# A change to a kernel

A Trainium2 kernel in raw Bass. Each change is traced through the code before it is run; then its result is given, and at the end why.

## The inputs

From the reference program:

~~~python
kernel_name = 'mk_macaron_d1_jaxref_r8_f661d2'
_drawn_inputs = setup_inputs
def setup_inputs(seed: int=0):
    np.random.seed(seed)
    _w = jnp.asarray
    def _L0_attn_setup():
        import jax, jax.numpy as jnp
        import numpy as np
        W_SEG = 256
        R = 4
        H = 16
        key = jax.random.key(seed)
        k0, k1, k2 = jax.random.split(key, 3)
        B, S, Hid = (2, 1024, 128)
        X = jax.random.normal(k0, (B, S, Hid), dtype=jnp.float32)
        Wq = jax.random.normal(k1, (Hid, Hid), dtype=jnp.float32) * 0.02
        bq = jnp.zeros((Hid,), jnp.float32)
        Wkv = jax.random.normal(k2, (Hid, 2 * Hid), dtype=jnp.float32) * 0.02
        bkv = jnp.zeros((2 * Hid,), jnp.float32)
        return {'X': X, 'Wq': Wq, 'bq': bq, 'Wkv': Wkv, 'bkv': bkv}
    _L0_attn_in = _L0_attn_setup()
    def _L0_ffn_setup():
        import jax, jax.numpy as jnp
        import numpy as np
        B, S, D, H, E = (4, 256, 128, 512, 8)
        key = jax.random.key(seed)
        ks = jax.random.split(key, 8)
        s_d = 1.0 / np.sqrt(D)
        s_h = 1.0 / np.sqrt(H)
        return {'x': jax.random.normal(ks[0], (B, S, D), dtype=jnp.float32), 'gate_w': jax.random.uniform(ks[1], (E, D), jnp.float32, -s_d, s_d), 'gate_b': jax.random.uniform(ks[2], (E,), jnp.float32, -s_d, s_d), 'w1': jax.random.uniform(ks[3], (E, H, D), jnp.float32, -s_d, s_d), 'b1': jax.random.uniform(ks[4], (E, H), jnp.float32, -s_d, s_d), 'w2': jax.random.uniform(ks[5], (E, D, H), jnp.float32, -s_h, s_h), 'b2': jax.random.uniform(ks[6], (E, D), jnp.float32, -s_h, s_h)}
    _L0_ffn_in = _L0_ffn_setup()
    _d = {'L0_attn_X': _L0_attn_in['X'], 'L0_attn_Wq': _L0_attn_in['Wq'], 'L0_attn_bq': _L0_attn_in['bq'], 'L0_attn_Wkv': _L0_attn_in['Wkv'], 'L0_attn_bkv': _L0_attn_in['bkv'], 'L0_ffn_gate_w': _L0_ffn_in['gate_w'], 'L0_ffn_gate_b': _L0_ffn_in['gate_b'], 'L0_ffn_w1': _L0_ffn_in['w1'], 'L0_ffn_b1': _L0_ffn_in['b1'], 'L0_ffn_w2': _L0_ffn_in['w2'], 'L0_ffn_b2': _L0_ffn_in['b2']}
    _x0 = _d['L0_attn_X']
    _d['L0_attn_X'] = jax.random.normal(jax.random.fold_in(jax.random.key(seed), 1), (32, 256, 128), dtype=_x0.dtype)
    del _x0
    return _d
def setup_inputs(seed=0):
    import zlib
    import numpy as np
    out = dict(_drawn_inputs(seed))
    spreads = {'L0_attn_bq': (0.0, 0.8), 'L0_attn_bkv': (0.0, 0.1)}
    factors = {'L0_attn_Wq': 8.0, 'L0_attn_Wkv': 2.919}
    for name, (base, spread) in spreads.items():
        noise = np.random.default_rng([zlib.crc32(name.encode()), seed]).standard_normal(out[name].shape)
        drawn = base * np.exp(spread * noise) if base else spread * noise
        out[name] = jnp.asarray(drawn.astype(out[name].dtype))
    for name, factor in factors.items():
        out[name] = (out[name] * factor).astype(out[name].dtype)
    return out
~~~

## The kernel

This version passes the check below. Parts that the changes do not touch are left out, as marked.

~~~python
from contextlib import ExitStack
import numpy as np
import concourse.bass as bass
from concourse import mybir
ALU = mybir.AluOpType
ACT = mybir.ActivationFunctionType
AX = mybir.AxisListType
ENGINE = mybir.EngineType
F32 = mybir.dt.float32
BF16 = mybir.dt.bfloat16
I32 = mybir.dt.int32
U32 = mybir.dt.uint32
P = 128
HEADS, HEAD_DIM, R = 16, 8, 4
CLASS_HEADS = HEADS // R
CLASS_CH = CLASS_HEADS * HEAD_DIM
ROWS = CLASS_HEADS // 2
PAIR = 2 * (HEAD_DIM + 1)
TOKENS_MAX = 8192
REGION = TOKENS_MAX // P + 1
SLOTS_MAX = 40
C_IDENT, C_TRI, C_IOTA, C_LOWER, C_HEAD, C_SLOT, C_REGION, C_EXPERT, C_END = (
# ... lines 23 to 36 left out
def macaron_kernel(nc, x, w_qkv, b_qkv, gate_w, gate_b, w1, b1, w2, b2, consts, out):
    TOKENS, D = x.shape
    E = gate_w.shape[1]
    HID = w1.shape[2]
    HC = HID // P
    CHUNKS = TOKENS // (P * R)
    TILES = TOKENS // P
    groups = {(0, 0): (0, 2), (0, 1): (2, 4), (0, 2): (6, 6), (0, 3): (12, 4),
              (1, 0): (0, 4), (1, 1): (4, 4), (1, 2): (8, 4), (1, 3): (12, 4)}
    phases = list(groups)
    phase_no = {k: i for i, k in enumerate(phases)}
    LAST = 3
    QUAD, QUADS = 4, 10
    RING = QUAD * QUADS
    WORK = TILES + E - 1
    SLOTS = -(-WORK // QUAD) * QUAD
    spans = {}
    for f in range(2):
        at = 0
# ... lines 56 to 61 left out
    def table_slots(k):
        return -(-spans[k][1] // QUAD) * QUAD - spans[k][0]
    W = D + 8
    C_MEAN, C_RSTD, C_TOKEN = D, D + 1, D + 7
    STATS = 6
    OUT_W = D + STATS
    NOBODY = 1 << 20
    PACK = HID + HC + D
    WEIGHT_SLOTS = 6
    HC_ACT = 3
    SEQ = P // 2
    EPS = 1e-5
    SCALE = float(1.0 / np.sqrt(HEAD_DIM))
    QKV = 3 * CLASS_CH
    TG_MAX = max(chunks for _, chunks in groups.values()) * R
    sorted_rows = nc.dram_tensor("sorted_rows", ((1 + E * REGION) * P, W), F32, kind="Internal").ap()
    sorted_tiles = sorted_rows.rearrange("(n p) w -> n p w", p=P)
    x1 = nc.dram_tensor("x1", (TOKENS, OUT_W), F32, kind="Internal").ap()
    x_chunks = x.rearrange("(c p r) d -> p c r d", p=P, r=R)
    x1_chunks = x1.rearrange("(c p r) d -> p c r d", p=P, r=R)
    norms = {**{("ffn0", at): chunks for (f, _), (at, chunks) in groups.items() if f == 0},
             ("attn", 0): 2, ("attn", 2): CHUNKS - 2,
             **{("ffn1", at): chunks for (f, _), (at, chunks) in groups.items() if f == 1}}
    norm_no = {step: i for i, step in enumerate(norms)}
    TN_MAX = max(norms.values()) * R
    STEPS = range(-3, CHUNKS + 2)
    stream = [("ffn0", c) for c in range(CHUNKS)]
    for j in STEPS:
        stream += [("attn", j + 3)] * (j + 3 < CHUNKS) + [("ffn1", j - 2)] * (0 <= j - 2)
    stream_no = {step: n for n, step in enumerate(stream)}
    def stream_bank(n):
        return n % 2 if stream[n][0] == "ffn0" else 0
# ... lines 94 to 100 left out
        for row, tile in zip(final, outs[ahead:ahead + len(final)]):
# ... lines 102 to 104 left out
    RANK_TILE = 14
    def number(f, i):
        return f * WORK + i
    def ring(f, i):
        return (f * SLOTS + i) % RING
    def quad_of(f, i):
        return (f * SLOTS + i) // QUAD % QUADS
# ... lines 112 to 119 left out
    with ExitStack() as ctx:
        def sb(name, shape, dt=F32):
            return ctx.enter_context(nc.sbuf_tensor(name, shape, dt))
        def sem(name):
            return ctx.enter_context(nc.semaphore(name))
        bank = [ctx.enter_context(nc.psum_tensor(f"bank{i}", [P, 512], F32)) for i in range(8)]
        cst = sb("cst", [P, C_END])
        ident = cst[:, C_IDENT:C_IDENT + P]
        expert_iota = cst[:, C_IOTA:C_IOTA + E]
# ... lines 129 to 141 left out
        wqkv_sb = sb("wqkv_sb", [P, R, QKV])
        bqkv_sb = sb("bqkv_sb", [P, R, QKV])
        gate_c = sb("gate_c", [P, E])
        wqkv_c = sb("wqkv_c", [P, R, QKV])
        x_sb = sb("x_sb", [P, CHUNKS * R, W])
        token_no = x_sb[:].bitcast(I32)[:, :, C_TOKEN]
        filler = sb("filler", [P, W])
# ... lines 149 to 151 left out
        rstd_a = sb("rstd_a", [P, CHUNKS * R])
# ... lines 153 to 158 left out
        std = sb("std", [P, TN_MAX])
        xc_T = sb("xc_T", [P, 2, R, P])
        raw = sb("raw", [P, TG_MAX, E])
        logits = sb("logits", [P, TG_MAX, E])
        top = sb("top", [P, TG_MAX])
        hit = sb("hit", [P, TG_MAX, E])
        first = sb("first", [P, TG_MAX])
# ... lines 166 to 174 left out
        before = sb("before", [P, E + 1])
# ... lines 176 to 194 left out
        V_SLOTS = 3
        qkv = sb("qkv", [P, R, QKV])
        qk = sb("qk", [P, 2, R, CLASS_CH])
        q_by_class = sb("q_by_class", [P, R, P])
        k_by_head = sb("k_by_head", [P, CLASS_HEADS, P])
        v_pairs = sb("v_pairs", [P, V_SLOTS, R, ROWS, 2, PAIR])
        row_max = sb("row_max", [P, R * CLASS_HEADS])
        probs = sb("probs", [P, 2, R, CLASS_HEADS * SEQ])
        probsT = sb("probsT", [P, R * ROWS, P])
        inv_sum = sb("inv_sum", [P, R * CLASS_HEADS])
        attended = sb("attended", [P, R * CLASS_HEADS, HEAD_DIM])
        consts_loaded, weights_loaded = sem("consts_loaded"), sem("weights_loaded")
        x_loaded = [sem(f"x_loaded{c}") for c in range(CHUNKS)]
        pack_loaded, w2_loaded = sem("pack_loaded"), sem("w2_loaded")
        average_made, eps_made = sem("average_made"), sem("eps_made")
        means_done, centred = sem("means_done"), sem("centred")
        numbered = sem("numbered")
        fillers_made, fillers_stored = sem("fillers_made"), sem("fillers_stored")
        blocks_cleared = sem("blocks_cleared")
        v_done = sem("v_done")
        var_ready, std_ready, rstd_ready = sem("var_ready"), sem("std_ready"), sem("rstd_ready")
        xc_done, xc_copied = sem("xc_done"), sem("xc_copied")
        logits_done, logits_taken = sem("logits_done"), sem("logits_taken")
        onehot_ready, ranks_done = sem("onehot_ready"), sem("ranks_done")
        routed, tabled = sem("routed"), sem("tabled")
# ... lines 220 to 227 left out
        qkv_done, qkv_scaled, qk_ready, v_ready = sem("qkv_done"), sem("qkv_scaled"), sem("qk_ready"), sem("v_ready")
        qkT_done, q_ready, k_ready = sem("qkT_done"), sem("q_ready"), sem("k_ready")
        scores_done, shifted, exp_done = sem("scores_done"), sem("shifted"), sem("exp_done")
        probsT_done, probsT_copied = sem("probsT_done"), sem("probsT_copied")
        ctx_done, ctx_used, x2_ready = sem("ctx_done"), sem("ctx_used"), sem("x2_ready")
        block = ctx.enter_context(nc.Block())
        def logits_bank(k):
            return 2 + k[1] % 2 if k[0] == 0 else 3
        def ranks_of(k):
            n = (groups[k][1] * R + 1) * E
            if k[0] == 0:
                return bank[6 + k[1] % 2][:, 0:n]
            if k[1] == LAST:
                return bank[7][:, 0:n]
            at = groups[k][1] * R * E
            return bank[3][:, at:at + n]
        def wait_landed(eng, q):
            for m in (q - 1, q):
                if m >= 0:
                    eng.wait_ge(landed[m % 2], 16 * (m // 2 + 1))
# ... lines 248 to 253 left out
        def _(sp):
# ... lines 255 to 257 left out
            sp.dma_start(w_pack[:, :, HID:HID + HC], b1.rearrange("p (e c) -> p e c", c=HC)).then_inc(pack_loaded, 16)
            sp.dma_start(w_pack[:, :, HID + HC:PACK], b2.partition_broadcast(P)).then_inc(pack_loaded, 16)
            sp.dma_start(w2_sb[:], w2).then_inc(w2_loaded, 16)
            sp.wait_ge(fillers_made, 2)
            sp.dma_start(sorted_tiles[0], filler[:]).then_inc(fillers_stored, 16)
            sp.wait_ge(fillers_stored, 16)
            sp.wait_ge(pack_loaded, 48)
# ... lines 265 to 316 left out
        def _(pool):
# ... lines 318 to 321 left out
            nc.gpsimd.memset(x_sb[:, :, D:C_TOKEN], 0.0).then_inc(numbered, 1)
            nc.gpsimd.memset(filler[:, 0:C_TOKEN], 0.0).then_inc(fillers_made, 1)
            nc.gpsimd.iota(filler_no, [[0, 1]], base=NOBODY, channel_multiplier=0).then_inc(fillers_made, 1)
            nc.gpsimd.memset(q_by_class[:], 0.0).then_inc(blocks_cleared, 1)
            nc.gpsimd.memset(v_pairs[:], 0.0).then_inc(blocks_cleared, 1)
            pool.wait_ge(blocks_cleared, 2)
            for h in range(2):
# ... lines 329 to 355 left out
        def _(act):
# ... lines 357 to 361 left out
            def deviation(step):
                act.wait_ge(var_ready, norm_no[step] + 1)
                n = norms[step] * R
                nc.scalar.activation(std[:, 0:n], var[:, 0:n], ACT.Sqrt, bias=eps[:]).then_inc(std_ready, 1)
            def copy_chunk(use, c):
                n = stream_no[use, c]
                act.wait_ge(xc_done, n + 1)
                nc.scalar.activation(xc_T[:, n % 2, :, :], bank[stream_bank(n)][:, :], ACT.Copy).then_inc(xc_copied, 1)
# ... lines 370 to 390 left out
            def attention_step(j):
                if 0 <= j + 2 < CHUNKS:
                    n = j + 2
                    act.wait_ge(qkv_done, n + 1)
                    if n >= 1:
                        act.wait_ge(v_ready, n)
                    for r in range(R):
                        i = n * R + r
                        last = nc.scalar.activation(qkv[:, r, :], bank[1][:, r * QKV:(r + 1) * QKV], ACT.Copy,
                                                    scale=rstd_a[:, i:i + 1])
                    last.then_inc(qkv_scaled, 1)
                if j + 3 < CHUNKS:
                    copy_chunk("attn", j + 3)
                if 0 <= j < CHUNKS:
                    for s in range(2):
                        act.wait_ge(probsT_done, 2 * j + s + 1)
                        nc.scalar.activation(probsT[:, 4 * s:4 * s + 4, :], bank[6 + s][:, :],
                                             ACT.Copy).then_inc(probsT_copied, 1)
                if 0 <= j - 2:
                    copy_chunk("ffn1", j - 2)
                if 0 <= j + 2 < CHUNKS:
                    act.wait_ge(qkT_done, j + 3)
                    for r in range(R):
                        s = slice(r * CLASS_CH, (r + 1) * CLASS_CH)
                        last = nc.scalar.activation(q_by_class[s, r, :], bank[2][s, 0:P], ACT.Copy)
                    last.then_inc(q_ready, 1)
                    for h in range(CLASS_HEADS):
                        last = nc.scalar.activation(k_by_head[:, h, :], bank[2][:, P:2 * P], ACT.Copy,
                                                    scale=head_mask[:, h:h + 1])
                    last.then_inc(k_ready, 1)
                if 0 <= j + 1 < CHUNKS:
                    for s in range(2):
                        act.wait_ge(shifted, 2 * (j + 1) + s + 1)
                        part = probs[:, (j + 1) % 2, 2 * s:2 * s + 2, :]
                        nc.scalar.activation(part, part, ACT.Exp, scale=SCALE).then_inc(exp_done, 1)
# ... lines 426 to 433 left out
            act.wait_ge(blocks_cleared, 2 + 2 * V_SLOTS)
            copy_chunk("attn", 0)
            deviation(("attn", 0))
            deviation(("attn", 2))
            for j in STEPS:
                if j > STEPS[0]:
                    attention_step(j)
                for g in range(LAST):
                    at, chunks = groups[1, g]
                    if j == at + chunks + 1:
                        deviation(("ffn1", at))
            experts(1, {0: lambda: deviation(("ffn1", groups[1, LAST][0]))})
        @block.vector
        def _(dve):
            count = [0]
            def done(ins):
                count[0] += 1
                return ins.then_inc(v_done, 1)
            def own():
                dve.wait_ge(v_done, count[0])
# ... lines 454 to 456 left out
            def centre():
                dve.wait_ge(means_done, 1)
                nc.vector.tensor_tensor(gate_c[:], gate_sb[:], bank[4][:, 0:E], ALU.subtract).then_inc(centred, 1)
                nc.vector.tensor_tensor(wqkv_c[:].rearrange("p r n -> p (r n)"),
                                        wqkv_sb[:].rearrange("p r n -> p (r n)"), bank[5][:, 0:R * QKV],
                                        ALU.subtract).then_inc(centred, 1)
            def moments(use, c):
                for i in range(c * R, (c + 1) * R):
                    done(nc.vector.bn_stats(stats[use][:, i, :], x_sb[:, i, 0:D]))
            def variance(step):
# ... lines 467 to 485 left out
            def invert(step):
                use, at = step
                n = norms[step] * R
                dve.wait_ge(std_ready, norm_no[step] + 1)
                nc.vector.reciprocal(rstd[use][:, at * R:at * R + n], std[:, 0:n]).then_inc(rstd_ready, 1)
                dve.wait_ge(rstd_ready, norm_no[step] + 1)
            def per_expert(ap, w):
                return ap.unsqueeze(1).to_broadcast([P, w, ap.shape[1]])
            def per_token(ap, w=E):
                return ap.unsqueeze(2).to_broadcast([P, ap.shape[1], w])
            def logits_of(k):
                n = groups[k][1] * R
                return bank[logits_bank(k)][:, 0:n * E].rearrange("p (t e) -> p t e", e=E)
            def take_logits(k):
                n = groups[k][1] * R
                dve.wait_ge(logits_done, sum(groups[k]) + k[0] * CHUNKS)
                done(nc.vector.tensor_copy(raw[:, 0:n], logits_of(k)))
                own()
                dve.sem_inc(logits_taken, 1)
            def pick(k, taken=False):
# ... lines 506 to 614 left out
            def whole(steps):
                for _ in steps:
                    pass
# ... lines 618 to 671 left out
            def attention_step(j):
# ... lines 673 to 690 left out
                if 0 <= j - 1 < CHUNKS:
                    n = j - 1
                    dve.wait_ge(ctx_done, n + 1)
                    got = bank[6][:, 0:R * ROWS * PAIR].rearrange("p (w d) -> p w d", d=HEAD_DIM + 1)
                    done(nc.vector.reciprocal(inv_sum[:], got[:, :, HEAD_DIM]))
                    own()
                    nc.vector.tensor_tensor(attended[:], got[:, :, 0:HEAD_DIM],
                                            inv_sum[:].unsqueeze(2).to_broadcast([P, R * CLASS_HEADS, HEAD_DIM]),
                                            ALU.mult).then_inc(ctx_used, 1)
                    dve.wait_ge(ctx_used, n + 1)
                    chunk = x_sb[:, n * R:(n + 1) * R, :]
                    mine = bass.AP(chunk.tensor, chunk.offset,
                                   [chunk.ap[0], [W + HEAD_DIM, R], [R * HEAD_DIM, CLASS_HEADS], [1, HEAD_DIM]])
                    nc.vector.tensor_tensor(mine, mine, attended[:].rearrange("p (r h) d -> p r h d", r=R),
                                            ALU.add).then_inc(x2_ready, 1)
                    dve.wait_ge(x2_ready, n + 1)
                    moments("ffn1", n)
                if 0 <= j + 1 < CHUNKS:
                    n = j + 1
                    for s in range(2):
                        dve.wait_ge(scores_done, 2 * n + s + 1)
                        sc = bank[4 + s][:, :].rearrange("p (h q) -> p h q", q=SEQ)
                        m = row_max[:, 8 * s:8 * s + 8]
                        done(nc.vector.tensor_reduce(m, sc, AX.X, ALU.max))
                        own()
                        nc.vector.tensor_tensor(
                            probs[:, n % 2, 2 * s:2 * s + 2, :].rearrange("p r (h q) -> p (r h) q", q=SEQ), sc,
                            m.unsqueeze(2).to_broadcast([P, 8, SEQ]), ALU.subtract).then_inc(shifted, 1)
            def first_moments(lo, hi):
                for c in range(lo, hi):
                    dve.wait_ge(x_loaded[c], 16)
                    moments("ffn0", c)
# ... lines 723 to 749 left out
            whole(list_tiles((0, 3)))
            dve.wait_ge(pack_loaded, 48)
            experts(0, {})
            for c in range(2):
                dve.wait_ge(x_loaded[c], 32)
            variance(("attn", 0))
            invert(("attn", 0))
            for c in range(2, CHUNKS):
                dve.wait_ge(x_loaded[c], 32)
            variance(("attn", 2))
            invert(("attn", 2))
            dve.wait_ge(blocks_cleared, 2 + 2 * V_SLOTS)
            for j in STEPS:
                attention_step(j)
                for g in range(LAST):
                    at, chunks = groups[1, g]
                    seen = at + chunks
                    if j == seen:
                        variance(("ffn1", at))
                    if j == seen + 1:
                        invert(("ffn1", at))
                    if j == seen + 2:
                        whole(pick((1, g)))
                    if j == seen + 4:
                        whole(place_rows((1, g)))
                        if (1, g) in spans and g < LAST - 1:
                            whole(list_tiles((1, g)))
            last = (1, LAST)
            variance(("ffn1", groups[last][0]))
            take_logits(last)
# ... lines 780 to 791 left out
        def _(pe):
            def transpose_chunk(use, c):
                n = stream_no[use, c]
                if use == "ffn1":
                    pe.wait_ge(x2_ready, c + 1)
                else:
                    pe.wait_ge(x_loaded[c], 16 if use == "ffn0" else 32)
                depth = 2 if use == "ffn0" else 1
                if n >= depth:
                    pe.wait_ge(xc_copied, n + 1 - depth)
                for r in range(R):
                    last = nc.tensor.transpose(bank[stream_bank(n)][:, r * P:(r + 1) * P], x_sb[:, c * R + r, 0:D],
                                               ident)
                last.then_inc(xc_done, 1)
            def gate(f, c):
                n = stream_no[f"ffn{f}", c]
                k = next(k for k in phases if k[0] == f and groups[k][0] <= c < sum(groups[k]))
                pe.wait_ge(xc_copied, n + 1)
                for r in range(R):
                    t = (c - groups[k][0]) * R + r
                    last = nc.tensor.matmul(bank[logits_bank(k)][:, t * E:(t + 1) * E], xc_T[:, n % 2, r, :], gate_c[:],
                                            start=True, stop=True)
                last.then_inc(logits_done, 1)
            def rank(k):
                n = groups[k][1] * R
                at = ranks_of(k)
                pe.wait_ge(onehot_ready, phase_no[k] + 1)
                for t in range(n):
                    later = at[:, (t + 1) * E:(n + 1) * E].rearrange("p (t e) -> p t e", e=E)
                    last = nc.tensor.matmul(later, ones[:], onehot[:, t:t + 1, :].to_broadcast([P, n - t, E]),
                                            start=(t == 0), stop=(t == n - 1), skip_group_check=True)
                    if t == 0:
                        nc.tensor.matmul(at[:, 0:n * E], tri[:], onehot[:, 0:n].rearrange("p t e -> p (t e)"),
                                         start=False, stop=False, skip_group_check=True)
                last.then_inc(ranks_done, 1)
# ... lines 827 to 869 left out
                        chores[i]()
                output(WORK - 1, of_quad[(WORK - 1) % QUAD])
            def attention_step(j):
                if 0 <= j + 2 < CHUNKS:
                    n = j + 2
                    m = stream_no["attn", n]
                    pe.wait_ge(xc_copied, m + 1)
                    if n >= 1:
                        pe.wait_ge(qkv_scaled, n)
                    for r in range(R):
                        last = nc.tensor.matmul(bank[1][:, r * QKV:(r + 1) * QKV], xc_T[:, m % 2, r, :],
                                                wqkv_c[:, r, :], start=True, stop=True)
                    last.then_inc(qkv_done, 1)
                if 0 <= j + 1 < CHUNKS:
                    n = j + 1
                    pe.wait_ge(q_ready, n + 1)
                    pe.wait_ge(k_ready, n + 1)
                    for r in range(R):
                        if n >= 1 and r % 2 == 0:
                            pe.wait_ge(shifted, 2 * n - 1 + r // 2)
                        for b in range(2):
                            s = slice(b * SEQ, (b + 1) * SEQ)
                            last = nc.tensor.matmul(bank[4 + r // 2][s, (r % 2) * 256:(r % 2) * 256 + 256],
                                                    q_by_class[:, r, s], k_by_head[:, :, s], start=True, stop=True)
                        if r % 2:
                            last.then_inc(scores_done, 1)
                if j + 3 < CHUNKS:
                    transpose_chunk("attn", j + 3)
                if 0 <= j < CHUNKS:
# ... lines 899 to 904 left out
                            last = nc.tensor.transpose(bank[6 + s][:, u * P:(u + 1) * P],
                                                       probs[:, j % 2, r, w * P:(w + 1) * P], ident)
                        last.then_inc(probsT_done, 1)
                if 0 <= j - 2:
                    transpose_chunk("ffn1", j - 2)
                if 0 <= j + 2 < CHUNKS:
                    pe.wait_ge(qk_ready, j + 3)
                    for s in range(2):
                        last = nc.tensor.transpose(bank[2][:, s * P:(s + 1) * P],
                                                   qk[:, s, :, :].rearrange("p r n -> p (r n)"), ident)
                    last.then_inc(qkT_done, 1)
                if 0 <= j < CHUNKS:
# ... lines 917 to 923 left out
                                                        v_pairs[:, j % V_SLOTS, u // ROWS, u % ROWS, b, :],
                                                        start=True, stop=True)
                    last.then_inc(ctx_done, 1)
                if 0 <= j - 2:
                    c = j - 2
                    for g in range(LAST):
                        at, chunks = groups[1, g]
                        if c == at + chunks:
                            pe.wait_ge(logits_taken, phase_no[1, g] + 1)
                        if c == at + chunks + 2:
                            pe.wait_ge(routed, phase_no[1, g] + 1)
                    gate(1, c)
            pe.wait_ge(consts_loaded, 16)
            pe.wait_ge(weights_loaded, 64)
            pe.wait_ge(average_made, 1)
# ... lines 939 to 941 left out
            for c in range(CHUNKS + 1):
                if c < CHUNKS:
                    transpose_chunk("ffn0", c)
                if c == 1:
                    pe.wait_ge(centred, 1)
                if c >= 1:
                    gate(0, c - 1)
                if c == 5:
                    rank((0, 0))
                if c == 10:
                    rank((0, 1))
            rank((0, 2))
            rank((0, 3))
            pe.wait_ge(w2_loaded, 16)
            experts(0, {})
            pe.wait_ge(centred, 2)
            pe.wait_ge(blocks_cleared, 2 + 2 * V_SLOTS)
            for j in STEPS:
                attention_step(j)
                for g in range(LAST):
                    if j == sum(groups[1, g]) + 3:
                        rank((1, g))
            pe.wait_ge(logits_taken, phase_no[1, LAST] + 1)
            pe.wait_ge(routed, phase_no[1, LAST - 1] + 1)
            experts(1, {RANK_TILE: lambda: rank((1, LAST))})
def kernel(L0_attn_X, L0_attn_Wq, L0_attn_bq, L0_attn_Wkv, L0_attn_bkv, L0_ffn_gate_w, L0_ffn_gate_b,
# ... lines 968 to 990 left out
    for name, a in arrays.items():
        a = np.ascontiguousarray(a)
        maps[f"in_{name}"] = a
        args.append(nc.dram_tensor(f"in_{name}", a.shape, mybir.dt.from_np(a.dtype), kind="ExternalInput").ap())
    args.append(nc.dram_tensor("out_x", arrays["x"].shape, F32, kind="ExternalOutput").ap())
    macaron_kernel(nc, *args)
    got = run_bass_kernel_spmd(nc, [maps], core_ids=[0])
    return got.results[0]["out_x"].reshape(shape)
~~~

## The check

Each version is built for the chip and then run in the instruction-level simulator with its race detector on. The run must end, and the outputs must be finite and agree with the reference within bounds. A version can fail by a data race, a semaphore race, a deadlock, NaN or inf, wrong values, a read of memory that it has not written, or a refusal by the build. The simulator fills memory that was never written with NaN and refuses most reads of bytes that still belong to an earlier tile.

## Change 1, to the kernel above

~~~diff
--- before.py
+++ after.py
@@ -73,6 +73,7 @@
     EPS = 1e-5
     SCALE = float(1.0 / np.sqrt(HEAD_DIM))
     QKV = 3 * CLASS_CH
+    QKVG = QKV + E
     TG_MAX = max(chunks for _, chunks in groups.values()) * R
     sorted_rows = nc.dram_tensor("sorted_rows", ((1 + E * REGION) * P, W), F32, kind="Internal").ap()
     sorted_tiles = sorted_rows.rearrange("(n p) w -> n p w", p=P)
@@ -80,14 +81,14 @@
     x_chunks = x.rearrange("(c p r) d -> p c r d", p=P, r=R)
     x1_chunks = x1.rearrange("(c p r) d -> p c r d", p=P, r=R)
     norms = {**{("ffn0", at): chunks for (f, _), (at, chunks) in groups.items() if f == 0},
-             ("attn", 0): 2, ("attn", 2): CHUNKS - 2,
+             ("attn", 0): 3, ("attn", 3): CHUNKS - 3,
              **{("ffn1", at): chunks for (f, _), (at, chunks) in groups.items() if f == 1}}
     norm_no = {step: i for i, step in enumerate(norms)}
     TN_MAX = max(norms.values()) * R
     STEPS = range(-3, CHUNKS + 2)
     stream = [("ffn0", c) for c in range(CHUNKS)]
     for j in STEPS:
-        stream += [("attn", j + 3)] * (j + 3 < CHUNKS) + [("ffn1", j - 2)] * (0 <= j - 2)
+        stream += [("attn", j + 3)] * (j + 3 < CHUNKS)
     stream_no = {step: n for n, step in enumerate(stream)}
     def stream_bank(n):
         return n % 2 if stream[n][0] == "ffn0" else 0
@@ -122,7 +123,10 @@
             return ctx.enter_context(nc.sbuf_tensor(name, shape, dt))
         def sem(name):
             return ctx.enter_context(nc.semaphore(name))
-        bank = [ctx.enter_context(nc.psum_tensor(f"bank{i}", [P, 512], F32)) for i in range(8)]
+        bank = [ctx.enter_context(nc.psum_tensor(f"bank{i}", [P, 512], F32)) for i in range(2)]
+        classes = ctx.enter_context(nc.psum_tensor("classes", [P, R, 512], F32))
+        bank += [classes[:, r, :] for r in range(R)]
+        bank += [ctx.enter_context(nc.psum_tensor(f"bank{i}", [P, 512], F32)) for i in range(6, 8)]
         cst = sb("cst", [P, C_END])
         ident = cst[:, C_IDENT:C_IDENT + P]
         expert_iota = cst[:, C_IOTA:C_IOTA + E]
@@ -142,7 +146,10 @@
         wqkv_sb = sb("wqkv_sb", [P, R, QKV])
         bqkv_sb = sb("bqkv_sb", [P, R, QKV])
         gate_c = sb("gate_c", [P, E])
-        wqkv_c = sb("wqkv_c", [P, R, QKV])
+        gate_mean = sb("gate_mean", [P, E])
+        wqkv_c = sb("wqkv_c", [P, R, QKVG])
+        gate_rows = sb("gate_rows", [P, E])
+        gate_by_class = sb("gate_by_class", [P, R, E])
         x_sb = sb("x_sb", [P, CHUNKS * R, W])
         token_no = x_sb[:].bitcast(I32)[:, :, C_TOKEN]
         filler = sb("filler", [P, W])
@@ -159,6 +166,8 @@
         std = sb("std", [P, TN_MAX])
         xc_T = sb("xc_T", [P, 2, R, P])
         raw = sb("raw", [P, TG_MAX, E])
+        raw_x1 = sb("raw_x1", [P, CHUNKS * R, E])
+        att_T = sb("att_T", [P, P])
         logits = sb("logits", [P, TG_MAX, E])
         top = sb("top", [P, TG_MAX])
         hit = sb("hit", [P, TG_MAX, E])
@@ -195,19 +204,21 @@
         V_SLOTS = 3
         qkv = sb("qkv", [P, R, QKV])
         qk = sb("qk", [P, 2, R, CLASS_CH])
-        q_by_class = sb("q_by_class", [P, R, P])
+        q_T = sb("q_T", [P, P])
         k_by_head = sb("k_by_head", [P, CLASS_HEADS, P])
         v_pairs = sb("v_pairs", [P, V_SLOTS, R, ROWS, 2, PAIR])
         row_max = sb("row_max", [P, R * CLASS_HEADS])
         probs = sb("probs", [P, 2, R, CLASS_HEADS * SEQ])
         probsT = sb("probsT", [P, R * ROWS, P])
         inv_sum = sb("inv_sum", [P, R * CLASS_HEADS])
-        attended = sb("attended", [P, R * CLASS_HEADS, HEAD_DIM])
+        attended = sb("attended", [P, 2, R * CLASS_HEADS, HEAD_DIM])
         consts_loaded, weights_loaded = sem("consts_loaded"), sem("weights_loaded")
         x_loaded = [sem(f"x_loaded{c}") for c in range(CHUNKS)]
         pack_loaded, w2_loaded = sem("pack_loaded"), sem("w2_loaded")
         average_made, eps_made = sem("average_made"), sem("eps_made")
         means_done, centred = sem("means_done"), sem("centred")
+        gate_rows_loaded, gate_ready = sem("gate_rows_loaded"), sem("gate_ready")
+        att_T_done, att_T_copied = sem("att_T_done"), sem("att_T_copied")
         numbered = sem("numbered")
         fillers_made, fillers_stored = sem("fillers_made"), sem("fillers_stored")
         blocks_cleared = sem("blocks_cleared")
@@ -232,15 +243,14 @@
         ctx_done, ctx_used, x2_ready = sem("ctx_done"), sem("ctx_used"), sem("x2_ready")
         block = ctx.enter_context(nc.Block())
         def logits_bank(k):
-            return 2 + k[1] % 2 if k[0] == 0 else 3
+            return bank[2 + k[1] % 2] if k[0] == 0 else bank[3][:, 256:512]
         def ranks_of(k):
             n = (groups[k][1] * R + 1) * E
             if k[0] == 0:
                 return bank[6 + k[1] % 2][:, 0:n]
             if k[1] == LAST:
                 return bank[7][:, 0:n]
-            at = groups[k][1] * R * E
-            return bank[3][:, at:at + n]
+            return bank[4][:, 256:256 + n]
         def wait_landed(eng, q):
             for m in (q - 1, q):
                 if m >= 0:
@@ -258,6 +268,11 @@
             sp.dma_start(w_pack[:, :, HID:HID + HC], b1.rearrange("p (e c) -> p e c", c=HC)).then_inc(pack_loaded, 16)
             sp.dma_start(w_pack[:, :, HID + HC:PACK], b2.partition_broadcast(P)).then_inc(pack_loaded, 16)
             sp.dma_start(w2_sb[:], w2).then_inc(w2_loaded, 16)
+            for r in range(R):
+                for h in range(CLASS_HEADS):
+                    row, channel = r * CLASS_CH + h * HEAD_DIM, (h * R + r) * HEAD_DIM
+                    sp.dma_start(gate_rows[row:row + HEAD_DIM, :],
+                                 gate_w[channel:channel + HEAD_DIM, :]).then_inc(gate_rows_loaded, 16)
             sp.wait_ge(fillers_made, 2)
             sp.dma_start(sorted_tiles[0], filler[:]).then_inc(fillers_stored, 16)
             sp.wait_ge(fillers_stored, 16)
@@ -322,7 +337,7 @@
             nc.gpsimd.memset(x_sb[:, :, D:C_TOKEN], 0.0).then_inc(numbered, 1)
             nc.gpsimd.memset(filler[:, 0:C_TOKEN], 0.0).then_inc(fillers_made, 1)
             nc.gpsimd.iota(filler_no, [[0, 1]], base=NOBODY, channel_multiplier=0).then_inc(fillers_made, 1)
-            nc.gpsimd.memset(q_by_class[:], 0.0).then_inc(blocks_cleared, 1)
+            nc.gpsimd.memset(gate_by_class[:], 0.0).then_inc(blocks_cleared, 1)
             nc.gpsimd.memset(v_pairs[:], 0.0).then_inc(blocks_cleared, 1)
             pool.wait_ge(blocks_cleared, 2)
             for h in range(2):
@@ -396,9 +411,11 @@
                         act.wait_ge(v_ready, n)
                     for r in range(R):
                         i = n * R + r
-                        last = nc.scalar.activation(qkv[:, r, :], bank[1][:, r * QKV:(r + 1) * QKV], ACT.Copy,
-                                                    scale=rstd_a[:, i:i + 1])
-                    last.then_inc(qkv_scaled, 1)
+                        nc.scalar.activation(qkv[:, r, :], bank[1][:, r * QKVG:r * QKVG + QKV], ACT.Copy,
+                                             scale=rstd_a[:, i:i + 1])
+                    nc.scalar.activation(raw_x1[:, n * R:(n + 1) * R, :],
+                                         bank[1][:, 0:R * QKVG].rearrange("p (r n) -> p r n", r=R)[:, :, QKV:QKVG],
+                                         ACT.Copy).then_inc(qkv_scaled, 1)
                 if j + 3 < CHUNKS:
                     copy_chunk("attn", j + 3)
                 if 0 <= j < CHUNKS:
@@ -406,16 +423,14 @@
                         act.wait_ge(probsT_done, 2 * j + s + 1)
                         nc.scalar.activation(probsT[:, 4 * s:4 * s + 4, :], bank[6 + s][:, :],
                                              ACT.Copy).then_inc(probsT_copied, 1)
-                if 0 <= j - 2:
-                    copy_chunk("ffn1", j - 2)
+                if 0 <= j - 1 < CHUNKS:
+                    act.wait_ge(att_T_done, j)
+                    nc.scalar.activation(att_T[:], bank[0][:, 0:P], ACT.Copy).then_inc(att_T_copied, 1)
                 if 0 <= j + 2 < CHUNKS:
                     act.wait_ge(qkT_done, j + 3)
-                    for r in range(R):
-                        s = slice(r * CLASS_CH, (r + 1) * CLASS_CH)
-                        last = nc.scalar.activation(q_by_class[s, r, :], bank[2][s, 0:P], ACT.Copy)
-                    last.then_inc(q_ready, 1)
+                    nc.scalar.activation(q_T[:], bank[1][:, 0:P], ACT.Copy).then_inc(q_ready, 1)
                     for h in range(CLASS_HEADS):
-                        last = nc.scalar.activation(k_by_head[:, h, :], bank[2][:, P:2 * P], ACT.Copy,
+                        last = nc.scalar.activation(k_by_head[:, h, :], bank[1][:, P:2 * P], ACT.Copy,
                                                     scale=head_mask[:, h:h + 1])
                     last.then_inc(k_ready, 1)
                 if 0 <= j + 1 < CHUNKS:
@@ -434,13 +449,14 @@
             act.wait_ge(blocks_cleared, 2 + 2 * V_SLOTS)
             copy_chunk("attn", 0)
             deviation(("attn", 0))
-            deviation(("attn", 2))
             for j in STEPS:
                 if j > STEPS[0]:
                     attention_step(j)
+                if j == 0:
+                    deviation(("attn", 3))
                 for g in range(LAST):
                     at, chunks = groups[1, g]
-                    if j == at + chunks + 1:
+                    if j == at + chunks:
                         deviation(("ffn1", at))
             experts(1, {0: lambda: deviation(("ffn1", groups[1, LAST][0]))})
         @block.vector
@@ -457,9 +473,21 @@
             def centre():
                 dve.wait_ge(means_done, 1)
                 nc.vector.tensor_tensor(gate_c[:], gate_sb[:], bank[4][:, 0:E], ALU.subtract).then_inc(centred, 1)
-                nc.vector.tensor_tensor(wqkv_c[:].rearrange("p r n -> p (r n)"),
-                                        wqkv_sb[:].rearrange("p r n -> p (r n)"), bank[5][:, 0:R * QKV],
+                done(nc.vector.tensor_copy(gate_mean[:], bank[4][:, 0:E]))
+                nc.vector.tensor_tensor(wqkv_c[:, :, 0:QKV], wqkv_sb[:],
+                                        bank[5][:, 0:R * QKV].rearrange("p (r n) -> p r n", r=R),
                                         ALU.subtract).then_inc(centred, 1)
+                dve.wait_ge(centred, 2)
+                nc.vector.tensor_copy(wqkv_c[:, :, QKV:QKVG],
+                                      gate_c[:].unsqueeze(1).to_broadcast([P, R, E])).then_inc(centred, 1)
+            def gate_for_attention():
+                dve.wait_ge(blocks_cleared, 2)
+                dve.wait_ge(gate_rows_loaded, 16 * R * CLASS_HEADS)
+                own()
+                for r in range(R):
+                    s = slice(r * CLASS_CH, (r + 1) * CLASS_CH)
+                    nc.vector.tensor_tensor(gate_by_class[s, r, :], gate_rows[s, :], gate_mean[s, :],
+                                            ALU.subtract).then_inc(gate_ready, 1)
             def moments(use, c):
                 for i in range(c * R, (c + 1) * R):
                     done(nc.vector.bn_stats(stats[use][:, i, :], x_sb[:, i, 0:D]))
@@ -495,11 +523,12 @@
                 return ap.unsqueeze(2).to_broadcast([P, ap.shape[1], w])
             def logits_of(k):
                 n = groups[k][1] * R
-                return bank[logits_bank(k)][:, 0:n * E].rearrange("p (t e) -> p t e", e=E)
+                return logits_bank(k)[:, 0:n * E].rearrange("p (t e) -> p t e", e=E)
             def take_logits(k):
-                n = groups[k][1] * R
+                at, n = groups[k][0] * R, groups[k][1] * R
                 dve.wait_ge(logits_done, sum(groups[k]) + k[0] * CHUNKS)
-                done(nc.vector.tensor_copy(raw[:, 0:n], logits_of(k)))
+                own()
+                done(nc.vector.tensor_tensor(raw[:, 0:n], logits_of(k), raw_x1[:, at:at + n, :], ALU.add))
                 own()
                 dve.sem_inc(logits_taken, 1)
             def pick(k, taken=False):
@@ -691,31 +720,45 @@
                 if 0 <= j - 1 < CHUNKS:
                     n = j - 1
                     dve.wait_ge(ctx_done, n + 1)
+                    if n >= 2:
+                        dve.wait_ge(att_T_done, n - 1)
+                    mine = attended[:, n % 2]
                     got = bank[6][:, 0:R * ROWS * PAIR].rearrange("p (w d) -> p w d", d=HEAD_DIM + 1)
                     done(nc.vector.reciprocal(inv_sum[:], got[:, :, HEAD_DIM]))
                     own()
-                    nc.vector.tensor_tensor(attended[:], got[:, :, 0:HEAD_DIM],
+                    nc.vector.tensor_tensor(mine, got[:, :, 0:HEAD_DIM],
                                             inv_sum[:].unsqueeze(2).to_broadcast([P, R * CLASS_HEADS, HEAD_DIM]),
                                             ALU.mult).then_inc(ctx_used, 1)
                     dve.wait_ge(ctx_used, n + 1)
                     chunk = x_sb[:, n * R:(n + 1) * R, :]
-                    mine = bass.AP(chunk.tensor, chunk.offset,
-                                   [chunk.ap[0], [W + HEAD_DIM, R], [R * HEAD_DIM, CLASS_HEADS], [1, HEAD_DIM]])
-                    nc.vector.tensor_tensor(mine, mine, attended[:].rearrange("p (r h) d -> p r h d", r=R),
+                    theirs = bass.AP(chunk.tensor, chunk.offset,
+                                     [chunk.ap[0], [W + HEAD_DIM, R], [R * HEAD_DIM, CLASS_HEADS], [1, HEAD_DIM]])
+                    nc.vector.tensor_tensor(theirs, theirs, mine.rearrange("p (r h) d -> p r h d", r=R),
                                             ALU.add).then_inc(x2_ready, 1)
                     dve.wait_ge(x2_ready, n + 1)
                     moments("ffn1", n)
                 if 0 <= j + 1 < CHUNKS:
+                    dve.wait_ge(scores_done, j + 2)
+                placing = None
+                for g in range(LAST):
+                    seen = sum(groups[1, g])
+                    if j == seen + 1:
+                        take_logits((1, g))
+                    if j == seen + 3:
+                        placing = place_rows((1, g))
+                        next(placing)
+                if 0 <= j + 1 < CHUNKS:
                     n = j + 1
                     for s in range(2):
-                        dve.wait_ge(scores_done, 2 * n + s + 1)
-                        sc = bank[4 + s][:, :].rearrange("p (h q) -> p h q", q=SEQ)
-                        m = row_max[:, 8 * s:8 * s + 8]
+                        sc = classes[:, 2 * s:2 * s + 2, 0:CLASS_HEADS * SEQ].rearrange("p r (h q) -> p r h q", q=SEQ)
+                        m = row_max[:, 8 * s:8 * s + 8].rearrange("p (r h) -> p r h", r=2)
                         done(nc.vector.tensor_reduce(m, sc, AX.X, ALU.max))
                         own()
                         nc.vector.tensor_tensor(
-                            probs[:, n % 2, 2 * s:2 * s + 2, :].rearrange("p r (h q) -> p (r h) q", q=SEQ), sc,
-                            m.unsqueeze(2).to_broadcast([P, 8, SEQ]), ALU.subtract).then_inc(shifted, 1)
+                            probs[:, n % 2, 2 * s:2 * s + 2, :].rearrange("p r (h q) -> p r h q", q=SEQ), sc,
+                            m.unsqueeze(3).to_broadcast([P, 2, CLASS_HEADS, SEQ]), ALU.subtract).then_inc(shifted, 1)
+                if placing:
+                    whole(placing)
             def first_moments(lo, hi):
                 for c in range(lo, hi):
                     dve.wait_ge(x_loaded[c], 16)
@@ -750,17 +793,19 @@
             whole(list_tiles((0, 3)))
             dve.wait_ge(pack_loaded, 48)
             experts(0, {})
-            for c in range(2):
+            for c in range(3):
                 dve.wait_ge(x_loaded[c], 32)
             variance(("attn", 0))
             invert(("attn", 0))
-            for c in range(2, CHUNKS):
-                dve.wait_ge(x_loaded[c], 32)
-            variance(("attn", 2))
-            invert(("attn", 2))
+            gate_for_attention()
             dve.wait_ge(blocks_cleared, 2 + 2 * V_SLOTS)
             for j in STEPS:
                 attention_step(j)
+                if j == 0:
+                    for c in range(3, CHUNKS):
+                        dve.wait_ge(x_loaded[c], 32)
+                    variance(("attn", 3))
+                    invert(("attn", 3))
                 for g in range(LAST):
                     at, chunks = groups[1, g]
                     seen = at + chunks
@@ -768,12 +813,9 @@
                         variance(("ffn1", at))
                     if j == seen + 1:
                         invert(("ffn1", at))
-                    if j == seen + 2:
-                        whole(pick((1, g)))
-                    if j == seen + 4:
-                        whole(place_rows((1, g)))
-                        if (1, g) in spans and g < LAST - 1:
-                            whole(list_tiles((1, g)))
+                        whole(pick((1, g), True))
+                    if j == seen + 3 and (1, g) in spans and g < LAST - 1:
+                        whole(list_tiles((1, g)))
             last = (1, LAST)
             variance(("ffn1", groups[last][0]))
             take_logits(last)
@@ -792,26 +834,34 @@
         def _(pe):
             def transpose_chunk(use, c):
                 n = stream_no[use, c]
-                if use == "ffn1":
-                    pe.wait_ge(x2_ready, c + 1)
-                else:
-                    pe.wait_ge(x_loaded[c], 16 if use == "ffn0" else 32)
+                pe.wait_ge(x_loaded[c], 16 if use == "ffn0" else 32)
                 depth = 2 if use == "ffn0" else 1
                 if n >= depth:
                     pe.wait_ge(xc_copied, n + 1 - depth)
+                if use == "attn" and c >= 5:
+                    pe.wait_ge(att_T_copied, c - 4)
                 for r in range(R):
                     last = nc.tensor.transpose(bank[stream_bank(n)][:, r * P:(r + 1) * P], x_sb[:, c * R + r, 0:D],
                                                ident)
                 last.then_inc(xc_done, 1)
-            def gate(f, c):
-                n = stream_no[f"ffn{f}", c]
-                k = next(k for k in phases if k[0] == f and groups[k][0] <= c < sum(groups[k]))
+            def gate(c):
+                n = stream_no["ffn0", c]
+                k = next(k for k in phases if k[0] == 0 and groups[k][0] <= c < sum(groups[k]))
                 pe.wait_ge(xc_copied, n + 1)
                 for r in range(R):
                     t = (c - groups[k][0]) * R + r
-                    last = nc.tensor.matmul(bank[logits_bank(k)][:, t * E:(t + 1) * E], xc_T[:, n % 2, r, :], gate_c[:],
+                    last = nc.tensor.matmul(logits_bank(k)[:, t * E:(t + 1) * E], xc_T[:, n % 2, r, :], gate_c[:],
                                             start=True, stop=True)
                 last.then_inc(logits_done, 1)
+            def gate_attended(c):
+                k = next(k for k in phases if k[0] == 1 and groups[k][0] <= c < sum(groups[k]))
+                at = (c - groups[k][0]) * R * E
+                if c == 0:
+                    pe.wait_ge(gate_ready, R)
+                pe.wait_ge(att_T_copied, c + 1)
+                nc.tensor.matmul(logits_bank(k)[:, at:at + R * E], att_T[:],
+                                 gate_by_class[:].rearrange("p r e -> p (r e)"), start=True,
+                                 stop=True).then_inc(logits_done, 1)
             def rank(k):
                 n = groups[k][1] * R
                 at = ranks_of(k)
@@ -870,29 +920,36 @@
                         chores[i]()
                 output(WORK - 1, of_quad[(WORK - 1) % QUAD])
             def attention_step(j):
+                if 0 <= j - 2:
+                    pe.wait_ge(shifted, 2 * min(j + 1, CHUNKS))
+                    gate_attended(j - 2)
+                for g in range(LAST):
+                    if j == sum(groups[1, g]) + 3:
+                        rank((1, g))
+                if 0 <= j + 1 < CHUNKS:
+                    n = j + 1
+                    pe.wait_ge(q_ready, n + 1)
+                    pe.wait_ge(k_ready, n + 1)
+                    if n >= 1:
+                        pe.wait_ge(shifted, 2 * n)
+                    for r in range(R):
+                        rows_r = slice(r * CLASS_CH, (r + 1) * CLASS_CH)
+                        for b in range(2):
+                            s = slice(b * SEQ, (b + 1) * SEQ)
+                            last = nc.tensor.matmul(classes[s, r, 0:CLASS_HEADS * SEQ], q_T[rows_r, s],
+                                                    k_by_head[rows_r, :, s], start=True, stop=True)
+                    last.then_inc(scores_done, 1)
                 if 0 <= j + 2 < CHUNKS:
                     n = j + 2
                     m = stream_no["attn", n]
                     pe.wait_ge(xc_copied, m + 1)
                     if n >= 1:
-                        pe.wait_ge(qkv_scaled, n)
+                        pe.wait_ge(q_ready, n)
+                        pe.wait_ge(k_ready, n)
                     for r in range(R):
-                        last = nc.tensor.matmul(bank[1][:, r * QKV:(r + 1) * QKV], xc_T[:, m % 2, r, :],
+                        last = nc.tensor.matmul(bank[1][:, r * QKVG:(r + 1) * QKVG], xc_T[:, m % 2, r, :],
                                                 wqkv_c[:, r, :], start=True, stop=True)
                     last.then_inc(qkv_done, 1)
-                if 0 <= j + 1 < CHUNKS:
-                    n = j + 1
-                    pe.wait_ge(q_ready, n + 1)
-                    pe.wait_ge(k_ready, n + 1)
-                    for r in range(R):
-                        if n >= 1 and r % 2 == 0:
-                            pe.wait_ge(shifted, 2 * n - 1 + r // 2)
-                        for b in range(2):
-                            s = slice(b * SEQ, (b + 1) * SEQ)
-                            last = nc.tensor.matmul(bank[4 + r // 2][s, (r % 2) * 256:(r % 2) * 256 + 256],
-                                                    q_by_class[:, r, s], k_by_head[:, :, s], start=True, stop=True)
-                        if r % 2:
-                            last.then_inc(scores_done, 1)
                 if j + 3 < CHUNKS:
                     transpose_chunk("attn", j + 3)
                 if 0 <= j < CHUNKS:
@@ -905,12 +962,18 @@
                             last = nc.tensor.transpose(bank[6 + s][:, u * P:(u + 1) * P],
                                                        probs[:, j % 2, r, w * P:(w + 1) * P], ident)
                         last.then_inc(probsT_done, 1)
-                if 0 <= j - 2:
-                    transpose_chunk("ffn1", j - 2)
+                if 0 <= j - 1 < CHUNKS:
+                    c = j - 1
+                    pe.wait_ge(ctx_used, c + 1)
+                    pe.wait_ge(xc_copied, CHUNKS + min(CHUNKS, j + 4))
+                    if c >= 1:
+                        pe.wait_ge(att_T_copied, c)
+                    nc.tensor.transpose(bank[0][:, 0:P], attended[:, c % 2].rearrange("p h d -> p (h d)"),
+                                        ident).then_inc(att_T_done, 1)
                 if 0 <= j + 2 < CHUNKS:
                     pe.wait_ge(qk_ready, j + 3)
                     for s in range(2):
-                        last = nc.tensor.transpose(bank[2][:, s * P:(s + 1) * P],
+                        last = nc.tensor.transpose(bank[1][:, s * P:(s + 1) * P],
                                                    qk[:, s, :, :].rearrange("p r n -> p (r n)"), ident)
                     last.then_inc(qkT_done, 1)
                 if 0 <= j < CHUNKS:
@@ -924,15 +987,6 @@
                                                         v_pairs[:, j % V_SLOTS, u // ROWS, u % ROWS, b, :],
                                                         start=True, stop=True)
                     last.then_inc(ctx_done, 1)
-                if 0 <= j - 2:
-                    c = j - 2
-                    for g in range(LAST):
-                        at, chunks = groups[1, g]
-                        if c == at + chunks:
-                            pe.wait_ge(logits_taken, phase_no[1, g] + 1)
-                        if c == at + chunks + 2:
-                            pe.wait_ge(routed, phase_no[1, g] + 1)
-                    gate(1, c)
             pe.wait_ge(consts_loaded, 16)
             pe.wait_ge(weights_loaded, 64)
             pe.wait_ge(average_made, 1)
@@ -945,7 +999,7 @@
                 if c == 1:
                     pe.wait_ge(centred, 1)
                 if c >= 1:
-                    gate(0, c - 1)
+                    gate(c - 1)
                 if c == 5:
                     rank((0, 0))
                 if c == 10:
@@ -954,13 +1008,10 @@
             rank((0, 3))
             pe.wait_ge(w2_loaded, 16)
             experts(0, {})
-            pe.wait_ge(centred, 2)
+            pe.wait_ge(centred, 3)
             pe.wait_ge(blocks_cleared, 2 + 2 * V_SLOTS)
             for j in STEPS:
                 attention_step(j)
-                for g in range(LAST):
-                    if j == sum(groups[1, g]) + 3:
-                        rank((1, g))
             pe.wait_ge(logits_taken, phase_no[1, LAST] + 1)
             pe.wait_ge(routed, phase_no[1, LAST - 1] + 1)
             experts(1, {RANK_TILE: lambda: rank((1, LAST))})
~~~

### Trace

1. The diff in order.
- Shapes: QKVG = 96 + 8 = 104. Attention norms become (attn, 0): 3 and (attn, 3): 13. The stream loses its ffn1 entries.
- PSUM: `classes` [P, 4, 512] now backs banks 2 to 5.
- SBUF: new gate_mean, gate_rows, gate_by_class, raw_x1, att_T and q_T. wqkv_c is widened and attended is doubled.
- Semaphores: gate_rows_loaded, gate_ready, att_T_done and att_T_copied are added.
- PSUM columns: logits_bank(1) is bank 3, columns 256:512. ranks_of (1, g) is bank 4 from column 256.
- SP: 16 DMAs fill gate_rows.
- Pool: the memset of q_by_class becomes one of gate_by_class.
- ACT: the qkv copies are followed by a raw_x1 copy. att_T and q_T copies are added, and the deviations move.
- DVE: centre, gate_for_attention, take_logits, attention_step and the norm schedule change.
- PE: gate_attended is added, scores use row tiles, bank 1 takes the q/k transposes, attended is transposed, and rank moves. Several waits go.

2. Does PSUM still fit and stay within banks? Two banks, four and two make eight. A class row holds 512 fp32, exactly 2 KiB. The qkv product takes 4*104 = 416 columns of bank 1. Logits for four chunks take 16*8 = 128 columns, 256 to 384. Ranks take 17*8 = 136, 256 to 392. All fit.

3. Are the row tiles legal? `classes[s, r, 0:CLASS_HEADS * SEQ], q_T[rows_r, s]` has K = 32 at partition 32r and outputs at partition 0 or 64. The Trainium skill's PSUM page says that different row tiles must not write one bank at the same time. Here row tile r writes only bank 2+r, so the four tiles are in four banks. Stationary and moving operands both start at partition 32r. This closes on the index r.

4. Bank 1 now has two uses per step. At j=-2, PE writes qkv for chunk 0, and ACT copies it and raises qkv_scaled. PE then waits `qk_ready, j + 3` = 1 before the transposes into bank 1. The DVE lines that raise qk_ready are left out. The next qkv write, at j=-1, waits q_ready and k_ready at 1, both raised after ACT has read the transposes. At j=13 it waits 15 for chunk 15. The removed PE wait on qkv_scaled is covered if qk_ready follows qkv_scaled, as its data requires.

5. Bank 0 alternates between chunk transposes and att_T. At j=1 PE waits xc_copied 16+5 = 21, which is attention chunks 0 to 4, all transposed by then. At j=2 the transpose of chunk 5 waits `att_T_copied, c - 4` = 1, raised by ACT at j=1. At j=16 the wait is 32, the full stream length. ACT takes chunk copy, probsT, att_T in the same order as PE produces them, so no cycle appears.

6. Is att_T or attended overwritten early? ACT writes att_T for chunk j-1 after att_T_done = j. On PE, gate_attended(j-2) comes before that transpose, and matmuls complete in order per the Trainium skill's tensor engine page. For attended, chunk 2 waits att_T_done 1, so slot 0 has been read. Closed.

7. Do PE and DVE collide in bank 3? At j=5 PE waits shifted 12, writes the logits of chunk 3, then scores for n=6, and raises scores_done to 7. DVE waits `scores_done, j + 2` = 7, then takes logits and own() completes it. Only afterwards does it raise shifted to 14, which PE awaits before gate_attended(4). At j=13 the same holds with 30. At j=17 the last chunk is written, and take_logits(last) waits logits_done 32. Closed.

8. Bank 4 ranks: PE runs rank((1, 0)) at j=7 after shifted 16. DVE starts place_rows after scores_done 9. If every read of the ranks lies before the first yield, shifted 18 protects it. The body of place_rows is left out, so this stays unresolved.

9. Norm order: DVE raises variance for (attn, 3) after attention_step(0), and ACT's deviation is also after its step 0. Scaling of chunk 3 begins at j=1. For ffn1 group 0, variance is at j=4 and invert at j=5, before pick. ACT's deviation is at j=4. The semaphore order 5, 6, 7 matches on both engines.

10. Gate operands: gate_rows is loaded by 16 DMAs, and the wait is 16*16 = 256. gate_mean is written by done() and own() precedes its use. gate_by_class is cleared before the `blocks_cleared, 2` wait, and gate_ready reaches R = 4. wqkv_c's extra columns are covered by centred 3, and centre's internal wait for 2 lets gate_c settle.

11. Who writes raw_x1 before its first read? Its only writer is ACT's `nc.scalar.activation(raw_x1[:, n * R:(n + 1) * R, :], ...)` in attention_step, with n from 0 at j=-2. That is after the first expert phase on ACT. No memset names it; the Pool hunk clears gate_by_class and v_pairs, not raw_x1.

12. The reader is `nc.vector.tensor_tensor(raw[:, 0:n], logits_of(k), raw_x1[:, at:at + n, :], ALU.add)`, with no condition on k[0]. Is take_logits called for f=0? The interior of pick is left out, so the semaphore is counted. The passing code's PE waits `logits_taken, phase_no[1, g] + 1`, which is 5 at g=0. Only one f=1 phase has been taken by then, so four increments must come from f=0. The only printed increment is `dve.sem_inc(logits_taken, 1)` inside take_logits. The final wait for 8 gives the same count: four f=1 phases and four f=0 phases. The formula `sum(groups[k]) + k[0] * CHUNKS` also provides for k[0] = 0.

13. First trip: k = (0, 0), at = 0, n = 8. DVE waits logits_done 2 and adds raw_x1[:, 0:8, :]. ACT has not reached attention, and PE has produced no QKVG product. Those bytes have never been written and the simulator holds NaN there. The own() before the add orders only DVE's v_done work and supplies no writer.

14. Even real contents would be wrong for f=0, since its logits need no x1 term. In f=1 the sum of raw_x1 and the attended product is the intended one, because attended is added to x in the same channels as gate_rows picks: `(h * R + r) * HEAD_DIM`.

15. Weighing: the attention pipeline closes on printed waits, with the rank reads in bank 4 left open. The raw_x1 read happens far earlier, on every schedule, and rests on the count of logits_taken. The forecast is NaN in the first router's logits. The cause is an unwritten read.

Verdict before the run: it produces NaN or inf (chance of passing: 6 in 100).

### Result

The version failed with a data race.

~~~text
RaceCondition: Single-core race (core 0)
READ(rstd_a) without proper synchronization with prior op WRITE(rstd_a) which is DVE instruction #553, but this READ is only synchronized with DVE instructions through #552.
Prior Instruction I-7030 : DVE Reciprocal wait:S[std_ready]>=5 out=[dt.float32@rstd_a_set:[[64, 128], [1, 12]]] in=[dt.float32@std_set:[[52, 128], [1, 12]]]  update:S[rstd_ready]++1
Current Instruction I-4926 : ACT Activation wait:S[qkv_done]>=1 out=[dt.float32@qkv_set:[[384, 128], [1, 96]]] in=[dt.float32@bank1_set:[[512, 128], [1, 96]], 0, dt.float32@rstd_a_set:[[64, 128], [1, 1]], 0] func=ActivationFunctionType.Copy 
~~~

## Trying a fix

ACT I-4926 scales chunk 0 with rstd_a, but the write, DVE reciprocal #553 (I-7030), is covered only through #552. `var_ready` 5 precedes `invert(("attn", 0))`, and PE's `qkv_done` carries no `rstd_ready`. Before, `deviation(("attn", 2))` preceded the loop; its `var_ready` 6 followed that reciprocal. The change moved the second deviation past `attention_step(0)`. Step 9 trusted norm order alone. Chunk 3 has the same slip at j=1: `var_ready` 6 precedes `invert(("attn", 3))`, while `shifted` 4 comes from DVE step 0. ACT needs `rstd_ready` 5 before chunk 0 and 6 before chunk 3. Waiting at the reader keeps the later norm schedule. Separately, steps 11 to 13 name the unwritten raw_x1 in `take_logits`; f=0 likely reaches it, so only f=1 should add it.

~~~diff
--- before.py
+++ after.py
@@ -408,4 +408,6 @@
                     n = j + 2
                     act.wait_ge(qkv_done, n + 1)
+                    if ("attn", n) in norm_no:
+                        act.wait_ge(rstd_ready, norm_no["attn", n] + 1)
                     if n >= 1:
                         act.wait_ge(v_ready, n)
@@ -529,5 +531,8 @@
                 dve.wait_ge(logits_done, sum(groups[k]) + k[0] * CHUNKS)
                 own()
-                done(nc.vector.tensor_tensor(raw[:, 0:n], logits_of(k), raw_x1[:, at:at + n, :], ALU.add))
+                if k[0] == 0:
+                    done(nc.vector.tensor_copy(raw[:, 0:n], logits_of(k)))
+                else:
+                    done(nc.vector.tensor_tensor(raw[:, 0:n], logits_of(k), raw_x1[:, at:at + n, :], ALU.add))
                 own()
                 dve.sem_inc(logits_taken, 1)
~~~

The reciprocals raise `rstd_ready` to 5 and 6, so both groups of rstd_a are ordered before their ACT reads. DVE waits for each count before the next increment, so the shared semaphore stays safe. ACT waits for 6 only at j=1, after giving `std_ready` 6 at j=0, so no cycle forms. The first router reads only written logits. The main remaining risk is the unprinted first yield of `place_rows`, on which the bank 4 reads depend. Chance of passing: 77 in 100.

The patched version passed the check.

The run confirms the two `rstd_ready` waits as a cure, though it was not made on a chip. They add only the missing order and give up no part of the change. The hunk in `take_logits` was not tested alone. "f=0 likely reaches it" guessed at left-out lines and is likely wrong: the failing run got past the first router to ACT's attention and reported no unwritten read.

## Why change 1 failed

The deciding rule comes from the Trainium skill's architecture overview: engines run in parallel and synchronise only through semaphores. Protection in the passing kernel was indirect, by a Sqrt's wait that the change moved behind the read; a wait on the reciprocal's own increment is direct. A chip can be harmed (not run): PE may finish before the reciprocal, and ACT then scales by stale values.

The trace in hindsight. Step 9 went wrong. It set "Scaling of chunk 3 begins at j=1" beside the new norm schedule and checked only the semaphore order of deviations and variances, taking program order on two engines as an order between them. Step 4 followed bank 1 through the same copy and never asked who completes its `scale` operand. Listing ACT's printed waits up to its read at j=-2 would have shown none that is ordered after the reciprocal.

Step 11 is right about who writes raw_x1 and when. Steps 12, 13 and 15 do not hold as a finding: the failing run reached ACT's attention, which follows the first router, and stopped there on a race. Step 12 inferred calls of `take_logits` for f=0 from "The only printed increment". The passing kernel's loop reached `logits_taken` 5 with only `whole(pick((1, g)))`, so left-out lines of `pick` take part in the count, and its parameter `taken=False` likely marks another path for logits not yet taken. The patched version adds raw_x1 only for f=1, so its pass does not by itself decide the point. Step 15 is also wrong that the attention pipeline "closes on printed waits", since no wait covers `scale` for chunks 0 and 3.

To carry over. When a change moves or delays a call that waits on a semaphore, list every later access, on that engine or on one that waits for it, which the wait ordered indirectly, scale operands included, and find a remaining order, direct or through other waits, that covers completion of the earlier access.
